# Job ordering in the attention schedule, routing step timing, and matmul order in the expert front loop

A Trainium2 kernel in raw Bass, reviewed for correctness before it was run.

## The reference

~~~python
import numpy as np
import jax
import jax.numpy as jnp
def _softmax(x, axis=-1):
    return jax.nn.softmax(x, axis=axis)
def _gelu(x):
    return jax.nn.gelu(x, approximate=True)
def _silu(x):
    return jax.nn.silu(x)
def _sigmoid(x):
    return jax.nn.sigmoid(x)
def _layernorm(x, axis=-1, eps=1e-05):
    m = jnp.mean(x, axis=axis, keepdims=True)
    v = jnp.var(x, axis=axis, keepdims=True)
    return (x - m) / jnp.sqrt(v + eps)
def _scatter_add(tgt, idx, src, axis=0):
    return tgt.at[idx].add(src)
def _segment_sum(src, seg, n):
    return jax.ops.segment_sum(src, seg, n)
kernel_name = 'mk_xattn_ffn_d2_seqx_r4_72fc23'
def setup_inputs(seed: int=0):
    np.random.seed(seed)
    _w = jnp.asarray
    def _rec_inputs():
        import jax
        import jax.numpy as jnp
        _rk = jax.random.key(seed)
        x = 7.22e-05 + 1 * jax.random.normal(jax.random.fold_in(_rk, 1), (4, 512, 256), jnp.float32)
        _lenS = 512 - jax.random.randint(jax.random.fold_in(_rk, 7), (4,), 0, max(1, 512 // 4) + 1, jnp.int32)
        _lenS2 = 512 - jax.random.randint(jax.random.fold_in(_rk, 8), (4,), 0, max(1, 512 // 4) + 1, jnp.int32)
        _ctx_1024P = jax.random.normal(jax.random.fold_in(_rk, 11), (4, 16, 256), jnp.float32)
        _ctx_1024c = jax.random.dirichlet(jax.random.fold_in(_rk, 511), 0.3 * jnp.ones((16,), jnp.float32), (4, 512))
        _ctx_1024t = jnp.einsum('bsk,bkd->bsd', _ctx_1024c, _ctx_1024P)
        _ctx_1024t = _ctx_1024t * jax.lax.rsqrt(jnp.mean(jnp.square(_ctx_1024t)) + 1e-12) * 0.953939
        ctx_1024 = 4.13588e-05 + 0.999923 * (_ctx_1024t + 0.3 * jax.random.normal(jax.random.fold_in(_rk, 611), (4, 512, 256), jnp.float32))
        return (x, ctx_1024)
    x, ctx_1024 = _rec_inputs()
    def _L0_xattn_setup():
        import jax, jax.numpy as jnp
        import numpy as np
        import math
        D_MODEL = 256
        N_HEADS = 16
        D_K = D_MODEL // N_HEADS
        B, L = (4, 512)
        def _heads(x):
            b, l, _ = x.shape
            return x.reshape(b, l, N_HEADS, D_K).transpose(0, 2, 1, 3)
        key = jax.random.key(seed)
        ks = jax.random.split(key, 11)
        s = 1.0 / math.sqrt(D_MODEL)
        inp = {'queries': jax.random.normal(ks[0], (B, L, D_MODEL), jnp.float32), 'keys': jax.random.normal(ks[1], (B, L, D_MODEL), jnp.float32), 'values': jax.random.normal(ks[2], (B, L, D_MODEL), jnp.float32), 'Wq': jax.random.normal(ks[3], (D_MODEL, D_MODEL), jnp.float32) * s, 'bq': jax.random.normal(ks[4], (D_MODEL,), jnp.float32) * s, 'Wk': jax.random.normal(ks[5], (D_MODEL, D_MODEL), jnp.float32) * s, 'bk': jax.random.normal(ks[6], (D_MODEL,), jnp.float32) * s, 'Wv': jax.random.normal(ks[7], (D_MODEL, D_MODEL), jnp.float32) * s, 'bv': jax.random.normal(ks[8], (D_MODEL,), jnp.float32) * s, 'Wo': jax.random.normal(ks[9], (D_MODEL, D_MODEL), jnp.float32) * s, 'bo': jax.random.normal(ks[10], (D_MODEL,), jnp.float32) * s}
        return inp
    _L0_xattn_all = _L0_xattn_setup()
    _L0_xattn_in = {k: v for k, v in _L0_xattn_all.items() if k in ('Wq', 'bq', 'Wk', 'bk', 'Wv', 'bv', 'Wo', 'bo')}
    del _L0_xattn_all
    def _L0_ffn_setup():
        import jax, jax.numpy as jnp
        import numpy as np
        B, T, H = (2, 512, 256)
        I = 1024
        HEADS = 4
        RET = 128
        NUM_EXPERTS = 1024
        NUM_KEYS = 64
        K = 8
        key = jax.random.key(seed)
        ks = jax.random.split(key, 7)
        return {'hidden_states': jax.random.normal(ks[0], (B, T, H), jnp.float32), 'W_up': jax.random.normal(ks[1], (I, H), jnp.float32) * 0.02, 'W_down': jax.random.normal(ks[2], (H, I), jnp.float32) * 0.02, 'W_q': jax.random.normal(ks[3], (HEADS * RET, H), jnp.float32) * 0.02, 'keys': jax.random.normal(ks[4], (HEADS, NUM_KEYS, 2, RET // 2), jnp.float32) * 0.02, 'down_embed': jax.random.normal(ks[5], (NUM_EXPERTS, H), jnp.float32) * 0.02, 'up_embed': jax.random.normal(ks[6], (NUM_EXPERTS, H), jnp.float32) * 0.02}
    _L0_ffn_all = _L0_ffn_setup()
    _L0_ffn_in = {k: v for k, v in _L0_ffn_all.items() if k in ('W_up', 'W_down', 'W_q', 'keys', 'down_embed', 'up_embed')}
    del _L0_ffn_all
    def _L1_xattn_setup():
        import jax, jax.numpy as jnp
        import numpy as np
        BETA = 256
        NUM_HEADS = 16
        NORM = (BETA // NUM_HEADS) ** (-0.5)
        key = jax.random.key(seed)
        ks = jax.random.split(key, 6)
        B, N = (4, 512)
        D_in_q = D_in_k = D_in_v = 256
        D_out_k = D_out_v = 256
        q = jax.random.normal(ks[0], (B, N, D_in_q), dtype=jnp.float32)
        k = jax.random.normal(ks[1], (B, N, D_in_k), dtype=jnp.float32)
        v = jax.random.normal(ks[2], (B, N, D_in_v), dtype=jnp.float32)
        Wq = jax.random.normal(ks[3], (D_out_k, D_in_q), dtype=jnp.float32) * D_in_q ** (-0.5)
        Wk = jax.random.normal(ks[4], (D_out_k, D_in_k), dtype=jnp.float32) * D_in_k ** (-0.5)
        Wv = jax.random.normal(ks[5], (D_out_v, D_in_v), dtype=jnp.float32) * D_in_v ** (-0.5)
        return {'q': q, 'k': k, 'v': v, 'Wq': Wq, 'Wk': Wk, 'Wv': Wv}
    _L1_xattn_all = _L1_xattn_setup()
    _L1_xattn_in = {k: v for k, v in _L1_xattn_all.items() if k in ('Wq', 'Wk', 'Wv')}
    del _L1_xattn_all
    def _L1_ffn_setup():
        import jax, jax.numpy as jnp
        import numpy as np
        E = 8
        K = 2
        C = 256
        F = 512
        EPS = 1e-05
        key = jax.random.key(seed)
        ks = jax.random.split(key, 6)
        x = jax.random.normal(ks[0], (2, 256, C), dtype=jnp.float32)
        ln_gamma = 1.0 + 0.02 * jax.random.normal(ks[1], (C,), dtype=jnp.float32)
        ln_beta = 0.02 * jax.random.normal(ks[2], (C,), dtype=jnp.float32)
        gate_w = jax.random.normal(ks[3], (E, C), dtype=jnp.float32) / np.sqrt(C)
        w1 = jax.random.normal(ks[4], (E, F, C), dtype=jnp.float32) / np.sqrt(C)
        w2 = jax.random.normal(ks[5], (E, C, F), dtype=jnp.float32) / np.sqrt(F)
        return {'x': x, 'ln_gamma': ln_gamma, 'ln_beta': ln_beta, 'gate_w': gate_w, 'w1': w1, 'w2': w2}
    _L1_ffn_all = _L1_ffn_setup()
    _L1_ffn_in = {k: v for k, v in _L1_ffn_all.items() if k in ('ln_gamma', 'ln_beta', 'gate_w', 'w1', 'w2')}
    del _L1_ffn_all
    return {'x': x, 'ctx_1024': ctx_1024, 'L0_xattn_Wq': _L0_xattn_in['Wq'], 'L0_xattn_bq': _L0_xattn_in['bq'], 'L0_xattn_Wk': _L0_xattn_in['Wk'], 'L0_xattn_bk': _L0_xattn_in['bk'], 'L0_xattn_Wv': _L0_xattn_in['Wv'], 'L0_xattn_bv': _L0_xattn_in['bv'], 'L0_xattn_Wo': _L0_xattn_in['Wo'], 'L0_xattn_bo': _L0_xattn_in['bo'], 'L0_ffn_W_up': _L0_ffn_in['W_up'], 'L0_ffn_W_down': _L0_ffn_in['W_down'], 'L0_ffn_W_q': _L0_ffn_in['W_q'], 'L0_ffn_keys': _L0_ffn_in['keys'], 'L0_ffn_down_embed': _L0_ffn_in['down_embed'], 'L0_ffn_up_embed': _L0_ffn_in['up_embed'], 'L1_xattn_Wq': _L1_xattn_in['Wq'], 'L1_xattn_Wk': _L1_xattn_in['Wk'], 'L1_xattn_Wv': _L1_xattn_in['Wv'], 'L1_ffn_ln_gamma': _L1_ffn_in['ln_gamma'], 'L1_ffn_ln_beta': _L1_ffn_in['ln_beta'], 'L1_ffn_gate_w': _L1_ffn_in['gate_w'], 'L1_ffn_w1': _L1_ffn_in['w1'], 'L1_ffn_w2': _L1_ffn_in['w2']}
def reference(x, ctx_1024, L0_xattn_Wq, L0_xattn_bq, L0_xattn_Wk, L0_xattn_bk, L0_xattn_Wv, L0_xattn_bv, L0_xattn_Wo, L0_xattn_bo, L0_ffn_W_up, L0_ffn_W_down, L0_ffn_W_q, L0_ffn_keys, L0_ffn_down_embed, L0_ffn_up_embed, L1_xattn_Wq, L1_xattn_Wk, L1_xattn_Wv, L1_ffn_ln_gamma, L1_ffn_ln_beta, L1_ffn_gate_w, L1_ffn_w1, L1_ffn_w2):
    import jax
    import jax.numpy as jnp
    def _L0_xattn_ref(queries, keys, values, Wq, bq, Wk, bk, Wv, bv, Wo, bo):
        import jax, jax.numpy as jnp
        import numpy as np
        import math
        D_MODEL = 256
        N_HEADS = 16
        D_K = D_MODEL // N_HEADS
        B, L = (4, 512)
        def _heads(x):
            b, l, _ = x.shape
            return x.reshape(b, l, N_HEADS, D_K).transpose(0, 2, 1, 3)
        Q = _heads(queries @ Wq.T + bq)
        K = _heads(keys @ Wk.T + bk)
        V = _heads(values @ Wv.T + bv)
        scores = jnp.einsum('bhqd,bhkd->bhqk', Q, K) / math.sqrt(D_K)
        t = jnp.arange(L, dtype=scores.dtype)
        time_bias = -0.1 * jnp.abs(t[None, :] - t[:, None])
        attn = jax.nn.softmax(scores + time_bias[None, None], axis=-1)
        out = jnp.einsum('bhqk,bhkd->bhqd', attn, V)
        out = out.transpose(0, 2, 1, 3).reshape(queries.shape[0], L, D_MODEL)
        return out @ Wo.T + bo
    def _L0_ffn_ref(hidden_states, W_up, W_down, W_q, keys, down_embed, up_embed):
        import jax, jax.numpy as jnp
        import numpy as np
        B, T, H = (2, 512, 256)
        I = 1024
        HEADS = 4
        RET = 128
        NUM_EXPERTS = 1024
        NUM_KEYS = 64
        K = 8
        b, t, hd = hidden_states.shape
        h, nk, _, n = keys.shape
        q = jnp.einsum('btd,ed->bte', hidden_states, W_q)
        q = q.reshape(b, t, 2, h, n).transpose(2, 0, 1, 3, 4)
        sim = jnp.einsum('pbthn,hkpn->pbthk', q, keys)
        scores_xy, idx_xy = jax.lax.top_k(sim, K)
        sx, sy = (scores_xy[0], scores_xy[1])
        ix, iy = (idx_xy[0], idx_xy[1])
        all_scores = (sx[..., :, None] + sy[..., None, :]).reshape(b, t, h, K * K)
        all_idx = (ix[..., :, None] * nk + iy[..., None, :]).reshape(b, t, h, K * K)
        scores, pk = jax.lax.top_k(all_scores, K)
        indices = jnp.take_along_axis(all_idx, pk, axis=-1)
        de = down_embed[indices]
        ue = up_embed[indices]
        w = jax.nn.silu(jnp.einsum('btd,bthkd->bthk', hidden_states, de) * jax.nn.softmax(scores, axis=-1))
        experts_states = jnp.einsum('bthk,bthkd->btd', w, ue)
        dense = jnp.einsum('bti,di->btd', jax.nn.silu(jnp.einsum('btd,id->bti', hidden_states, W_up)), W_down)
        return dense + experts_states
    def _L1_xattn_ref(q, k, v, Wq, Wk, Wv):
        import jax, jax.numpy as jnp
        import numpy as np
        BETA = 256
        NUM_HEADS = 16
        NORM = (BETA // NUM_HEADS) ** (-0.5)
        qp = jax.nn.relu(jnp.einsum('bnd,od->bno', q, Wq))
        kp = jax.nn.relu(jnp.einsum('bnd,od->bno', k, Wk))
        vp = jax.nn.relu(jnp.einsum('bnd,od->bno', v, Wv))
        B, N, D = qp.shape
        dh = D // NUM_HEADS
        qh = qp.reshape(B, N, NUM_HEADS, dh)
        kh = kp.reshape(B, N, NUM_HEADS, dh)
        vh = vp.reshape(B, N, NUM_HEADS, vp.shape[-1] // NUM_HEADS)
        E = NORM * jnp.einsum('bqhd,bkhd->bhqk', qh, kh)
        A = jax.nn.softmax(E, axis=-1)
        out = jnp.einsum('bhqk,bkhd->bqhd', A, vh)
        return out.reshape(B, N, -1)
    def _L1_ffn_ref(x, ln_gamma, ln_beta, gate_w, w1, w2):
        import jax, jax.numpy as jnp
        import numpy as np
        E = 8
        K = 2
        C = 256
        F = 512
        EPS = 1e-05
        B, T, Cc = x.shape
        xf = x.reshape(-1, Cc)
        mu = jnp.mean(xf, axis=-1, keepdims=True)
        var = jnp.var(xf, axis=-1, keepdims=True)
        rn = (xf - mu) * jax.lax.rsqrt(var + EPS) * ln_gamma + ln_beta
        logits = rn @ gate_w.T
        probs = jax.nn.softmax(logits, axis=-1)
        rw, sel = jax.lax.top_k(probs, K)
        comb = jnp.sum(jax.nn.one_hot(sel, E, dtype=xf.dtype) * rw[..., None], axis=1)
        h = jax.nn.gelu(jnp.einsum('nc,efc->enf', xf, w1), approximate=False)
        y = jnp.einsum('enf,ecf->enc', h, w2)
        out = jnp.einsum('enc,ne->nc', y, comb)
        return out.reshape(B, T, Cc)
    x = x + _L0_xattn_ref(_layernorm(x, axis=-1), ctx_1024, ctx_1024, L0_xattn_Wq, L0_xattn_bq, L0_xattn_Wk, L0_xattn_bk, L0_xattn_Wv, L0_xattn_bv, L0_xattn_Wo, L0_xattn_bo)
    x = x + _L0_ffn_ref(_layernorm(x, axis=-1), L0_ffn_W_up, L0_ffn_W_down, L0_ffn_W_q, L0_ffn_keys, L0_ffn_down_embed, L0_ffn_up_embed)
    x = x + _L1_xattn_ref(_layernorm(x, axis=-1), ctx_1024, ctx_1024, L1_xattn_Wq, L1_xattn_Wk, L1_xattn_Wv)
    x = x + _L1_ffn_ref(_layernorm(x, axis=-1), L1_ffn_ln_gamma, L1_ffn_ln_beta, L1_ffn_gate_w, L1_ffn_w1, L1_ffn_w2)
    return x
_drawn_inputs = setup_inputs
def setup_inputs(seed=0):
    import zlib
    import numpy as np
    out = dict(_drawn_inputs(seed))
    spreads = {}
    factors = {'L0_xattn_bq': 3.164,
     'L0_xattn_bk': 200.0,
     'L0_ffn_W_q': 8.0,
     'L0_ffn_keys': 8.0,
     'L0_ffn_down_embed': 4.575,
     'L0_ffn_up_embed': 5.056,
     'L1_ffn_ln_gamma': 29.244,
     'L1_ffn_ln_beta': 25.209}
    for name, (base, spread) in spreads.items():
        noise = np.random.default_rng([zlib.crc32(name.encode()), seed]).standard_normal(out[name].shape)
        drawn = base * np.exp(spread * noise) if base else spread * noise
        out[name] = jnp.asarray(drawn.astype(out[name].dtype))
    for name, factor in factors.items():
        out[name] = (out[name] * factor).astype(out[name].dtype)
    return out
~~~

## The kernel before

This version passed the check below.

Parts that the change does not touch are left out, as marked.

~~~python
from collections import Counter, namedtuple
from contextlib import ExitStack
import numpy as np
import concourse.bass as bass
from concourse import mybir
ALU = mybir.AluOpType
ACT = mybir.ActivationFunctionType
AX = mybir.AxisListType.X
F32 = mybir.dt.float32
F32R = mybir.dt.float32r
F16 = mybir.dt.float16
U32 = mybir.dt.uint32
P = 128
B, T, D = 4, 512, 256
TT, KC = T // P, D // P
H, DH = 16, 16
HG = 4
NG = H // HG
NU = NG * TT
NPAIR = H // 2
SCALE = DH ** -0.5
BIAS, UNITS = 0.1, 10
HALF = 64
BROW = 3 * DH
NB = 2 * TT
MROW = (BROW + NB, BROW)
LEAD = 7
LASTU = B * NU
JBANK = (0, 1, 7)
AHEAD = (0, 1, 7, 2, 3, 4)
EARLY = (0, 1, 3, 2, 4, 5)
LAST = (7, 6)
OBANK = 6
FF = 1024
FC = FF // P
NE = 1024
EC = NE // P
RH, NK, RD = 4, 64, 64
NX = NE // NK
YK = NK // 2
DELTA = 2.0 ** -22
NTL = B * TT
FRONT, YBANK = 6, 7
RING, KEEP = 3, (3, 3, 2, 3)
ME, MF = 8, 512
MC = MF // P
EPS = 1e-5
SEED, NEWTON = 0x5F3759DF, 3
NTOK = B * T
CAP = NTOK
NTILE = (2 * NTOK - ME) // P + ME
XROWS = ME * CAP + NTILE * P
XW = D + ME + 2
EW = 4 * MC * D
TAB = {"expert": (0, ME), "upto": (ME, (ME - 1) * ME), "tile": (ME + (ME - 1) * ME, NTILE)}
# ... lines 56 to 58 left out
NTAB = sum(TAB["token"])
def shape_constants():
    k = np.arange(T)
    rows = np.zeros((NB + 1, 2, T), np.float32)
    for c in range(TT):
        here = (k // P == c)
        rows[2 * c, 0] = np.where(here, -1, 0)
        rows[2 * c + 1, 0] = np.where(here, k - P * c, 0)
        rows[2 * c, 1] = np.where(here, 0, np.abs(k - P * c))
        rows[2 * c + 1, 1] = np.sign(k // P - c)
    rows[NB, 0] = 1
    i = np.arange(P)
    sel = np.zeros((2 * NK, 2, NX, YK), np.float32)
    for j in range(2):
        for y in range(YK):
            sel[YK * j + y, j, :, y] = 1
        for x in range(NX):
            sel[NK + x, j, x, :] = 1
    low = np.stack([(i % HALF) // DH == part for part in (1, 2)], 1).astype(np.float32)
    e = np.arange(ME)
    tab = np.zeros((P, NTAB), np.float32)
    def put(name, value):
        at, n = TAB[name]
        tab[:, at:at + n] = value
    put("expert", e)
    put("upto", (e[None, :] <= e[:-1, None]).reshape(-1))
    put("tile", np.arange(NTILE))
    put("row", i[:, None])
    put("base", CAP * e)
    put("token", P * np.arange(B * TT)[None, :] + i[:, None])
    return {
        "c_tab": tab, "c_before": (i[:, None] < i[None, :]).astype(np.float16),
        "c_ident": np.eye(P, dtype=np.float32),
        "c_dist": np.abs(i[:, None] - i[None, :]).astype(np.float32),
        "c_rows": rows, "c_low": low,
        "c_sel": sel.reshape(2 * NK, -1),
    }
Job = namedtuple("Job", "n kind b i by done bank after")
EMPTIED_BY_ACT = ("xt", "v", "on", "gt", "wr", "gb")
PREPARE = {-22: ("xt", 0), -21: ("xt", 1), -20: ("k", 0), -17: ("k", 1), -16: ("q", 0), -15: ("q", 1), -13: ("v", 0), -12: ("v", 1)}
PREPARE_SECOND = {-16: ("k", 0), -15: ("k", 1), -14: ("xt", 0), -13: ("xt", 1), -12: ("q", 0), -11: ("q", 1), -10: ("v", 0), -9: ("v", 1)}
FINISH = {21: ("on", 0), 22: ("on", 1), 23: ("wo", 0), 24: ("wo", 1)}
ROUTE = {25: ("gt", 0), 26: ("gt", 1), 27: ("gl", 0), 31: ("rk", 0)}
FIRST = (("xt", 0), ("xt", 1), ("k", 0), ("k", 1), ("q", 0))
START = {-3: ("q", 1), 8: ("wr", 0), 9: ("wr", 1), 13: ("gb", 0)}
MORE = {0: 6, 1: 6, 2: 6, 3: 5, 4: 5, 5: 5, 6: 5, 7: 5, 8: 5}
AHEAD_B = {57: ("nx", 0), 58: ("ns", 0), 59: ("ns", 1), 60: ("nt", 0), 61: ("nt", 1), 62: ("nx", 1)}
SPLIT_OUT = (8, 15, 20, 27, 32, 39, 44, 51)
LOAD_RAW = (15, 16, 22, 28, 34, 40)
BUSY = {LASTU + 5: 2, LASTU + 13: 3}
STEPS = (range(-HG, LASTU + 9), range(-HG, LASTU + 18))
PREPARE_1 = {-18: ("k", 0), -17: ("k", 1), -14: ("xt", 0), -13: ("xt", 1), -12: ("q", 0), -11: ("q", 1), -10: ("v", 0), -9: ("v", 1)}
PREPARED = ((None, PREPARE_1, PREPARE, PREPARE), (None, PREPARE_SECOND, PREPARE, PREPARE))
STACKS = (None, 10, 12, 12)
NEXT_CTX = ((2, -9), (-HG, -9))
def attention_jobs():
    n, count, table, at, turn, last = 0, {"a": 0, "d": 0}, [], {}, Counter(), {}
    for L in range(2):
        steps = {}
        def add(U, kind, b, i):
            nonlocal n
            by = "a" if kind in EMPTIED_BY_ACT else "d"
            count[by] += 1
            if L == 0 and U != "first" and U > LASTU:
                banks = LAST
            else:
                banks = AHEAD if L == 0 and U != "first" and U < 0 else EARLY if L and U < 0 else JBANK
            bank = banks[turn[banks] % len(banks)]
            turn[banks] += 1
            job = Job(n, kind, b, i, by, count[by], bank, last.get(bank))
            at[L, kind, b, i] = last[bank] = job
            steps.setdefault(U, []).append(job)
            n += 1
        steps["first"] = []
        scored = 0
        for kind, i in FIRST if L == 0 else ():
            add("first", kind, 0, i)
        for U in STEPS[L]:
            steps.setdefault(U, [])
            extra = []
            for b in range(B):
                prepare = PREPARED[L][b]
                if b and U - NU * b in prepare:
                    extra.append((prepare[U - NU * b][0], b, prepare[U - NU * b][1]))
                late = (FINISH, ROUTE)[L]
                if U - NU * b in late:
                    extra.append((late[U - NU * b][0], b, late[U - NU * b][1]))
            if L == 0 and U in START:
                extra.append((START[U][0], 0, START[U][1]))
            if L == 0 and U in AHEAD_B:
                extra.append((AHEAD_B[U][0], 0, AHEAD_B[U][1]))
            more = MORE.get(U, 4)
            scores = [("s", n // (4 * NU), n % (4 * NU)) for n in range(scored, min(scored + more, 4 * LASTU))]
            scored += more
            for kind, b, i in scores[:2] + extra + scores[2:]:
                add(U, kind, b, i)
            if U >= 6 and U % 4 == 2 and U - 6 < LASTU:
                add(U, "ot", (U - 6) // NU, (U - 6) % NU // 4)
            if U == -1:
                if L == 0:
                    add(U, "v", 0, 0)
                add(U, "m", 0, 0)
                if L == 0:
                    add(U, "v", 0, 1)
            if U == 2:
                add(U, "m", 0, 1)
            if U % 4 == 1 and 1 < U < LASTU - 3:
                add(U, "m", (U + 3) // NU, (U + 3) % NU // 4)
        table.append(steps)
    return table, at, n, count
def front_order():
    order = []
    for s in range(NTL + 3):
        if 0 <= s - 3 < NTL:
            order += [("at", s - 3, 0), ("at", s - 3, 1)]
        if s + 2 < NTL:
            order.append(("sim", s + 2, 0))
        if s % 2 and (s + 3) // 2 < NTL // 2:
            order.append(("xt", (s + 3) // 2, 0))
        if s in (13, 14):
            order.append(("k", 0, s - 13))
        if s == 15:
            order += [("v", 0, 0), ("v", 0, 1), ("cx", 0, 0), ("cx", 0, 1), ("q", 0, 0), ("q", 0, 1)]
        if 2 <= s + 1 < NTL:
            order.append(("T", s + 1, 0))
    return order
def ring_order():
    order = []
    for s in range(NTL + 1):
        if s < NTL:
            order += [("S", s, h) for h in range(RH)]
        if s:
            order.append(("ff", s - 1, 0))
    return order
# ... lines 193 to 200 left out
def build(nc, a, out):
    ctx = ExitStack()
    with ctx:
        sb = lambda name, shape, dt=F32: ctx.enter_context(nc.sbuf_tensor(name, shape, dt))
        sem = lambda name: ctx.enter_context(nc.semaphore(name))
        rows = nc.dram_tensor("qk_rows", (2, B, 4, 3, P, T), F32, kind="Internal").ap()
        xg = nc.dram_tensor("expert_rows", (XROWS, XW), F32, kind="Internal").ap()
        yg = nc.dram_tensor("expert_out", (2 * NTOK, D), F32, kind="Internal").ap()
        wx = nc.dram_tensor("expert_weights_split", (ME, P, EW), F32, kind="Internal").ap()
# ... lines 210 to 250 left out
        eb = lambda name, shape, dt=F32: early.enter_context(nc.sbuf_tensor(name, shape, dt))
# ... lines 252 to 263 left out
        with ExitStack() as first:
            wst = first.enter_context(nc.sbuf_tensor("wst", [P, 2, EW], F32R))
# ... lines 266 to 355 left out
        ps = ctx.enter_context(nc.psum_tensor("ps", [P, 8, 512], F32))
# ... lines 357 to 397 left out
        NQK, NW, NLATE, NCI = 2, 6, 9, 2
# ... lines 399 to 405 left out
        def _(sp):
# ... lines 407 to 427 left out
            def load_stacks(L, b, g):
                if b:
                    sp.wait_ge(s_st, 2 * (LASTU * L + NU * (b - 1) + 4 * g + 3) + 2)
                if g == 0:
                    sp.wait_ge(s_dw, rows_out(B * L + b + 1))
# ... lines 433 to 463 left out
            def attention(L):
                for U in STEPS[L]:
                    for b in range(B):
                        u = U - NU * b
                        if u + 2 in (0, 4, 8, 12) and (L or U + 2):
                            load_max(L, b, (u + 2) // 4)
# ... lines 470 to 532 left out
            for i in range(3):
                sp.wait_ge(s_yo[i], 16 * len(range(i, NTILE, 3)))
            for b in range(B):
                for i in range(2):
# ... lines 537 to 542 left out
        def _(pool):
# ... lines 544 to 648 left out
            for U in range(LASTU):
# ... lines 650 to 667 left out
                if U in (45, 46):
                    add_bo(U - 43)
                e, part = divmod(U - 5, 6)
                if 0 <= e < ME:
                    if part == 0:
# ... lines 673 to 748 left out
                    own(pool.tensor_tensor(half, flat(rs3), flat(rs3), ALU.mult))
                    own.wait()
                    own(pool.tensor_tensor(half, half, flat(vv), ALU.mult))
                    own.wait()
                    own(pool.tensor_scalar(half, half, -0.5, 1.5, ALU.mult, ALU.add))
                    own.wait()
                    own(pool.tensor_tensor(flat(rs3), flat(rs3), half, ALU.mult))
                    own.wait()
                pool.sem_inc(s_rs3, 1)
            def norm3(b):
                pool.wait_ge(s_rs3, b + 1)
                if b >= 2:
                    pool.wait_ge(s_sent[b % 2], 16 * 2 * TT)
                for t in range(TT):
                    pool.tensor_scalar(pay[:, b % 2, t, 0:D], x_tok[:, b, t, :], mv3[:, t, 0:1], rs3[:, 0, t:t + 1],
                                       ALU.subtract, ALU.mult).then_inc(s_ln3, 1)
            def send_rows(b, blocks):
                pool.wait_ge(s_ln3, TT * (b + 1))
                pool.wait_ge(s_rows, b + 1)
                pool.wait_ge(s_zero, 64)
                for t in blocks:
                    for s in range(2):
                        pool.indirect_dma_start(xg, bass.IndirectOffsetOnAxis(ap=rowi[:, b, s, t:t + 1], axis=0), pay[:, b % 2, t, :], None,
                                                bounds_check=XROWS - 1, oob_is_err=False).then_inc(s_sent[b % 2], 16)
            norm(1, 1)
            for U in STEPS[1]:
                if U >= 6 and U % 4 == 2 and U - 6 < LASTU - 4:
                    b, g = divmod((U - 6) // 4, NG)
                    cols = slice(64 * g, 64 * g + 64)
                    pool.wait_ge(s_jd, at[1, "ot", b, g].done)
                    pool.tensor_tensor(x_tok[:, b, :, cols], x_tok[:, b, :, cols], on[:, :, cols], ALU.add).then_inc(s_res, 1)
                if U == 2:
                    rstd2_newton(2, 4)
                if U in (7, 23):
                    norm(1, 2 + (U - 7) // NU)
                b, part = divmod(U - 21, NU)
                if 0 <= b < B - 1 and part == 0:
                    ln3_newton(b)
                    norm3(b)
                b, part = divmod(U - 33, NU)
                if 0 <= b < B - 1 and part < TT:
                    send_rows(b, (part,))
                if b == B - 1:
                    norm3(b)
                    send_rows(b, range(TT))
                if U in range(11, 27, 2):
                    if U == 11:
                        pool.wait_ge(s_rowin, 16 * 2)
                    load_expert((U - 11) // 8, (U - 11) // 2 % 4)
                if U in range(41, 57, 2):
                    if U == 41:
                        pool.wait_ge(s_job, at[1, "v", B - 1, 1].n + 1)
                        pool.wait_ge(s_dw, rows_out(2 * B))
                    load_expert(2 + (U - 41) // 8, (U - 41) // 2 % 4)
            for j in range(NTILE):
                if j == 0:
                    pool.wait_ge(s_tile, 1)
                pool.wait_ge(s_meta, j + 1)
                pool.wait_ge(s_y, j + 1)
                pool.indirect_dma_start(yg, bass.IndirectOffsetOnAxis(ap=dest[:, j:j + 1], axis=0), yo[:, j % 3, :], None,
                                        bounds_check=2 * NTOK - 1, oob_is_err=False).then_inc(s_yo[j % 3], 16)
        @block.scalar
        def _(act):
            for dst, src in ((wk[0][:], kcut(a["wk0"])), (bqk[:, 1, :], a["bk"])):
                act.dma_start(dst, src).then_inc(s_wk, 16)
            for dst, src in ((wq[0][:], kcut(a["wq0"])), (bqk[:, 0, :], a["bq"]), (wv[0][:], kcut(a["wv0"]))):
                act.dma_start(dst, src).then_inc(s_wqk, 16)
            def empty(L, job):
                act.wait_ge(s_job, job.n + 1)
                src = ps[:, job.bank, :]
                if job.kind == "xt":
                    act.copy(xnT[:, job.i, :], src).then_inc(s_ja, 1)
                if job.kind == "on":
                    if L == 0 and job.b == B - 1 and job.i == 0:
                        act.wait_ge(s_top, 2)
                    act.copy(xnT[:, job.i, :], src).then_inc(s_ja, 1)
                if job.kind == "nx":
                    if job.i == 0:
                        act.wait_ge(s_dw, rows_out(B))
                    act.copy(xst[job.i][:, 0].rearrange("p k t -> p (k t)"), src).then_inc(s_bh, 1)
                if job.kind == "nt":
                    act.copy(turned[job.i][:, 0], src).then_inc(s_bh, 1)
                if job.kind == "gt":
                    act.copy(xnT3[:, job.i, :], src).then_inc(s_ja, 1)
                if job.kind == "wr":
# ... lines 834 to 859 left out
            def attention(L):
# ... lines 861 to 869 left out
                for U in STEPS[L]:
# ... lines 871 to 880 left out
                    if U >= 5 and U % 4 == 1 and U - 5 < LASTU:
                        n = (Ug - 5) // 4
                        act.wait_ge(s_pv, 4 * n + 4)
                        if U > 5:
                            act.wait_ge(s_job, at[L, "ot", (U - 9) // NU, (U - 9) % NU // 4].n + 1)
                        act.copy(oT[:], ps[:, OBANK, :]).then_inc(s_oT, 1)
                    if L == 0 and U == LASTU + 1:
# ... lines 888 to 899 left out
                    if L == 0 and U == 24:
                        act.copy(one_row[0:1, 0, :].rearrange("p (a t) -> p a t", t=P), ones[0:1, :].unsqueeze(1).broadcast_to([1, T // P, P])).then_inc(s_one, 1)
                    if L == 1 and U >= 30 and U % NU == 14 and U < 30 + LASTU:
                        act.wait_ge(s_gm, (U - 30) // NU + 1)
                        act.activation(ee[:], lg2[:], ACT.Exp).then_inc(s_ge, 1)
                    for half in range(2):
# ... lines 906 to 911 left out
                        if half == 0:
                            for job in table[L][U]:
                                if job.kind in ("xt", "k", "q", "v", "on", "gt", "wr", "gb", "nx", "nt"):
                                    empty(L, job)
            def first_pairs(kind):
# ... lines 917 to 1070 left out
        def _(pe):
# ... lines 1072 to 1078 left out
            def products(dst, lhs, rhs, first, last):
                for i, j in ((0, 0), (0, 1), (1, 0)):
                    ins = pe.matmul(dst, lhs(i), rhs(j), start=(first and i == j == 0), stop=(last and i == 1))
                return ins
            def extra(L, job, part):
                b, i = job.b, job.i
                dst = ps[:, job.bank, :]
                if part == 0:
                    bank_free(job)
                if job.kind in ("xt", "on", "gt") and part == 0:
                    src = {"xt": xn, "on": on, "gt": x_tok[:, b]}[job.kind]
                    if job.kind == "on":
                        pe.wait_ge(s_jd, at[L, "ot", b, NG - 1].done)
                    for t in range(TT):
                        if job.kind == "xt" and i == 0:
                            pe.wait_ge(s_ln if b else s_ln0, TT * ((B - 1) * L + b - 1 if b else L) + t + 1)
                        if job.kind == "gt" and i == 0 and t == 0:
                            pe.wait_ge(s_res, NG * (b + 1))
                        ins = pe.transpose(dst[:, t * P:(t + 1) * P], src[:, t, i * P:(i + 1) * P], ident[:])
                    ins.then_inc(s_job, 1)
                if job.kind == "gl" and part == 0:
                    pe.wait_ge(s_ja, at[1, "gt", b, 1].done)
                    for t in range(TT):
                        for k in range(KC):
# ... lines 1103 to 1133 left out
                if job.kind == "nt" and part == 0:
# ... lines 1135 to 1137 left out
                    ins.then_inc(s_job, 1)
                if job.kind == "rk" and part == 0:
                    pe.wait_ge(s_pick, b + 1)
                    for t in range(TT + 1):
# ... lines 1142 to 1163 left out
            def score(L, job):
                v, i = divmod(job.i, 4)
                pair, t, s = v // 2, 2 * (v % 2) + i // 2, i % 2
                if v % 4 == 0 and i == 0:
# ... lines 1168 to 1174 left out
            def scores_by_key(L, U, half):
                b, u = divmod(U, NU)
                g, c = divmod(u, TT)
                n = NG * (B * L + b) + g
                if c == 0 and half == 0:
# ... lines 1180 to 1187 left out
            def values(L, U):
                b, u = divmod(U, NU)
                g, c = divmod(u, TT)
                Ug = LASTU * L + U
                if L == 0:
# ... lines 1193 to 1225 left out
            def attention(L):
# ... lines 1227 to 1239 left out
                for job in table[L]["first"]:
                    if job.kind == "k" and job.i == 1:
                        pe.wait_ge(s_conv, 2)
                        pe.wait_ge(s_wqk, 16 * 3)
                        pe.wait_ge(s_ja, at[0, "xt", 0, 1].done)
                        first_pairs("q")
                    for part in range(2):
                        extra(L, job, part)
                if L:
                    pe.wait_ge(s_rowin, 16 * 2)
                for U in STEPS[L]:
                    if L and U == 0:
                        for bank in EARLY[2:]:
                            emptied_by(last_ahead(1, bank))
                    if L and U in BUSY:
                        keep_busy(BUSY[U])
                    if L == 0 and U == LASTU + 1:
                        pe.wait_ge(s_e, 2 * LASTU)
                        pe.wait_ge(s_sel, 2)
                        logits(0, 0)
                        logits(0, 1)
                    if L == 0 and U == LASTU + 4:
                        for bank in (0, 1):
                            emptied_by(max(job for job in at.values() if job.n < at[0, "ot", B - 1, NG - 1].n and job.bank == bank))
                        hidden(0)
                        logits(0, 2)
                        logits(0, 3)
                    if L == 0 and U == 0:
                        for bank in AHEAD[3:]:
                            emptied_by(last_ahead(0, bank))
                    jobs = table[L][U]
                    around = [job for job in jobs if L == 0 and U == -1 and job.kind == "v"]
                    scores = [job for job in jobs if job.kind == "s"]
                    extras = [job for job in jobs if job not in around and job.kind in ("xt", "k", "q", "v", "on", "wo", "gt", "gl", "rk", "wr", "gb", "nx", "ns", "nt")]
                    keys = 0 <= U < LASTU
                    if keys:
                        scores_by_key(L, U, 0)
                    if L and U == 0:
                        pe.wait_ge(s_x2, NTL // 2)
                    for job in scores[0:1]:
                        score(L, job)
                    for job in scores[1:2]:
                        score(L, job)
                    for job in extras:
                        extra(L, job, 0)
                        extra(L, job, 1)
                    if keys:
                        scores_by_key(L, U, 1)
                    for job in scores[2:]:
                        score(L, job)
                    if L and U < 0:
                        finish_part(NTL - 2, U + HG)
                    for job in around[0:1]:
                        for part in range(2):
                            extra(L, job, part)
                    if 1 <= U <= LASTU:
                        values(L, U - 1)
                    for job in jobs:
                        if job.kind == "ot":
                            turn_out(L, job)
                        if job.kind == "m":
                            turn_max(L, job)
                    if L and U == -1:
                        finish_tile(NTL - 1)
                    for job in around[1:2]:
                        for part in range(2):
                            extra(L, job, part)
            def front_free(item):
                n = front[item]
                if n:
                    pe.wait_ge(s_fe, n)
                    kind, m, _ = order6[n - 1]
                    if kind == "xt":
                        pe.wait_ge(*x_split(m))
                    if kind == "T":
                        pe.wait_ge(*t_split(m))
                    if kind in "kq":
                        pe.wait_ge(s_pre, {"k": 1, "q": 3}[kind] + order6[n - 1][2])
            def pair_free(item):
                i = pairs[item]
                if i >= 2:
                    kind, m, h = order4[i - 2]
                    pe.wait_ge(*((s_fs, m + 1) if kind == "ff" else (s_pm, RH * m + h + 1)))
                return ps[:, 2 + 2 * (i % 2):4 + 2 * (i % 2), :]
            def turn_norm(p):
                front_free(("xt", p, 0))
                pe.wait_ge(s_n1, 2 * p + 2)
                for k in range(KC):
# ... lines 1328 to 1337 left out
            def turn_sim(n):
# ... lines 1339 to 1342 left out
                ins.then_inc(s_front, 1)
            def hidden(n):
                pe.wait_ge(s_wl, 1)
                pe.wait_ge(*x_split(n // 2))
# ... lines 1347 to 1396 left out
                    ins.then_inc(s_fd, 1)
            attention(0)
            pe.wait_ge(s_late, 16 * 8)
            def finish_part(n, part):
                if part < 2:
                    turn_weights(n, part)
                    ff_down(n, part)
                if part == 2:
                    add_experts(n, range(EC))
            def finish_tile(n):
                for part in range(3):
                    finish_part(n, part)
            def first_projection(kind, i):
                front_free((kind, 0, i))
                w, src = (wk, ctxT[:, 0]) if kind == "k" else (wq, xnT)
                if kind == "k" and i == 0:
                    pe.wait_ge(s_ctx[0], 16 * 3)
                if kind == "q" and i == 0:
                    pe.wait_ge(s_fe, front["cx", 0, 1] + 1)
                for k in range(KC):
                    ins = pe.matmul(ps[:, FRONT, :], w[1][:, k, i * P:(i + 1) * P], src[:, k, :], start=(k == 0), stop=(k == KC - 1))
                ins.then_inc(s_front, 1)
            def first_values(i):
                front_free(("v", 0, i))
                for h in range(2):
                    t = 2 * i + h
                    for k in range(KC):
                        ins = pe.matmul(ps[:, FRONT, h * D:(h + 1) * D], ctxT[:, 0, k, t * P:(t + 1) * P], wv[1][:, k, :], start=(k == 0), stop=(k == KC - 1))
                ins.then_inc(s_front, 1)
            def first_xt(i):
                front_free(("cx", 0, i))
                pe.wait_ge(s_cn, 2 * i + 2)
                for k in range(KC):
                    for t in range(2):
                        ins = pe.transpose(ps[:, FRONT, k * 2 * P + t * P:k * 2 * P + (t + 1) * P], xnb[:, t, k * P:(k + 1) * P], ident[:])
                ins.then_inc(s_front, 1)
            for s in range(NTL):
                y = s - 3
                if s:
                    logits(s, 0)
                    logits(s, 1)
                    hidden(s)
                if y >= 0:
                    turn_weights(y, 0)
                    ff_down(y, 0)
                    turn_weights(y, 1)
                    ff_down(y, 1)
                    add_experts(y, range(0, 3))
                if s == 15:
                    first_values(0)
                if s:
                    logits(s, 2)
                if s == 0:
                    pe.wait_ge(s_jd, at[0, "wo", B - 1, 1].done)
                if s + 2 < NTL:
                    similarity(s + 2)
                if s == 15:
                    first_values(1)
                if y >= 0:
                    add_experts(y, range(3, 6))
                if s:
                    logits(s, 3)
                if s % 2 and (s + 3) // 2 < NTL // 2:
                    turn_norm((s + 3) // 2)
                if s in (13, 14):
                    first_projection("k", s - 13)
                if s == 15:
                    first_xt(0)
                if y >= 0:
                    add_experts(y, range(6, EC))
                if s == 15:
                    first_xt(1)
                if s:
                    ff_up(s - 1)
                if 2 <= s + 1 < NTL:
                    turn_sim(s + 1)
                if s == 15:
                    first_projection("q", 0)
                    first_projection("q", 1)
            ff_up(NTL - 1)
            finish_tile(NTL - 3)
# ... lines 1478 to 1526 left out
        def _(dve):
# ... lines 1528 to 1556 left out
            def empty(L, job):
# ... lines 1558 to 1560 left out
                if job.kind == "s":
                    v, r = divmod(i, 4)
                    n = NG * (B * L + b) + v // 4
                    col = 8 * (r % 2) + 4 * (v // 2 % 2) + 2 * (v % 2) + r // 2
# ... lines 1565 to 1585 left out
                if job.kind == "ot":
# ... lines 1587 to 1595 left out
                    if (L, b, i) == (1, B - 1, NG - 1):
                        cols = slice(64 * i, 64 * i + 64)
                        dve.wait_ge(s_jd, job.done)
                        dve.tensor_tensor(x_tok[:, b, :, cols], x_tok[:, b, :, cols], on[:, :, cols], ALU.add).then_inc(s_res, 1)
                if job.kind == "gl":
                    gate_logits(job, src)
                if job.kind == "rk":
                    place_tokens(job, src)
                if job.kind == "wo":
# ... lines 1605 to 1608 left out
            def attention(L):
# ... lines 1610 to 1618 left out
                for U in STEPS[L]:
# ... lines 1620 to 1629 left out
                    if L == 0 and U == -1:
                        batch_stats(3)
                        root_seed(rstd[:, 1:B, :].rearrange("p b t -> p (b t)"), mv[:, 1:B, :, 1], root[:, 0, TT:B * TT]).then_inc(s_lnv, 1)
                    b, part = divmod(U - 26, NU)
                    if L == 0 and 0 <= b < 3 and part in (0, 1):
                        if part == 0:
                            dve.wait_ge(s_jd, at[0, "wo", b, 1].done)
                        stats(TT * b, x_tok[:, b], range(2 * part, 2 * part + 2))
                        if part:
                            moments(TT * b, mv1[:, TT * b:TT * (b + 1)])
                    if L == 0 and U == 50:
                        own_wait(root_seed(rstd1[:, 0:TT], mv1[:, 0:TT, 1], root[:, 0, 0:TT]))
                    if L == 0 and 51 <= U < 51 + NEWTON:
                        own_wait(root_round(rstd1[:, 0:TT]))
                    if L == 0 and U in (54, 57):
                        norm1_first((U - 54) // 3)
                    if L == 0 and U in (59, 61):
                        top8((U - 59) // 2)
                    if L == 0 and U == LASTU:
                        root_seed(rstd1[:, TT:3 * TT], mv1[:, TT:3 * TT, 1], root[:, 0, 0:2 * TT]).then_inc(s_v1, 1)
                    if L == 0 and U == LASTU + 1:
                        dve.wait_ge(s_wh, 1)
                        dve.tensor_tensor(downs[1], wdown_e[:], downs[0].bitcast(F32), ALU.subtract).then_inc(s_wl, 1)
                    if L == 0 and U == LASTU + 4:
                        mask(0, 0)
                        mask(0, 1)
                        times_hidden(0, 0)
                        mask(0, 2)
                        times_hidden(0, 1)
                        norms8(0)
                        mask(0, 3)
                        times_hidden(0, 2)
                        times_hidden(0, 3)
                    b, part = divmod(U - 19, NU)
                    if L == 1 and 0 <= b < B:
                        if part in (0, 1):
                            dve.wait_ge(s_res, NG * (b + 1))
                            stats(0, x_tok[:, b], range(2 * part, 2 * part + 2))
                        if part == 1:
                            ln3_variance(b)
                        if part == 2:
                            ln3_root(b)
                        if part == 9:
                            gate_top(b)
                        if part == 10:
                            gate_index(b)
                        if part == 11:
                            gate_pick(b)
                        if part == 12:
                            gate_weights(b)
                        if part == 13:
                            place_rows(b)
            def first_pairs(kind):
                which = int(kind == "k")
                dve.wait_ge(s_fb, 16 * 2)
                dve.wait_ge(s_crow, 2 - which)
                if kind == "q":
                    dve.wait_ge(s_conv, 3)
                for e in range(2):
                    n = 2 * (1 - which) + e
                    dve.wait_ge(s_fpl, n + 1)
                    for s in range(2):
                        r = slice(HALF * s, HALF * s + BROW)
                        dve.scalar_tensor_tensor(out=(sk if which else sq)[r, e, :], in0=ps[r, 2 + n, :], scalar=bfirst[r, which, 0, e:e + 1],
                                                 in1=first_high[r, n, :].bitcast(F32), op0=ALU.add, op1=ALU.subtract).then_inc(s_fp, 1)
            def norm1_first(p):
                dve.wait_ge(s_job, at[0, "xt", B - 1, 1].n + 1)
                dve.wait_ge(s_jd, at[0, "wo", 0, 1].done)
                for t in range(2 * p, 2 * p + 2):
                    dve.tensor_scalar(xnb_first[p][:, t % 2, :], x_tok[:, 0, t, :], mv1[:, t, 0:1], rstd1[:, t:t + 1], ALU.subtract, ALU.mult).then_inc(s_n1, 1)
            def top8(n):
                r = n % RING
                if n >= 2:
                    dve.wait_ge(s_cl, n - 1)
                dve.wait_ge(*(s_jd, at[0, "ns", 0, n].done) if n < 2 else (s_fe, front["sim", n, 0] + 1))
                sim = simcat[n % 2].rearrange("p (h s k) -> p h s k", h=RH, s=2)
                for h in range(RH):
                    for s in range(2):
                        own(dve.max(sxy[:, r, h, s, :], sim[:, h, 1 - s]))
                own.wait()
                own(dve.tensor_tensor(s64[:, n % 2], sxy[:, r, :, 0, :].unsqueeze(3).broadcast_to([P, RH, 8, 8]),
                                      sxy[:, r, :, 1, :].unsqueeze(2).broadcast_to([P, RH, 8, 8]), ALU.add))
                own(dve.tensor_reduce(mag[:], sxy[:, r].rearrange("p h s j -> p h (s j)"), AX, ALU.add, apply_absolute_value=True))
                for h in range(RH):
                    own(dve.max_index(ix8[:, h, :], sxy[:, r, h, 0, :], sim[:, h, 1]))
                own.wait()
                for h in range(RH):
                    own(dve.max(v8[:, r, h, :], s64[:, n % 2, h].rearrange("p i j -> p (i j)")))
                own(dve.tensor_scalar(ixg[:, r], ix8[:], float(NX), None, ALU.is_ge))
                both = sxy[:, r].rearrange("p h s j -> p (h s) j")
# ... lines 1720 to 1768 left out
            def gate_top(b):
# ... lines 1770 to 1773 left out
                dve.tensor_tensor(lg2[:], lg[:], mx8[:, :, 0:1].broadcast_to([P, TT, ME]), ALU.subtract).then_inc(s_gm, 1)
            def gate_index(b):
                for t in range(TT):
                    own(dve.max_index(mi8[:, t, :], mx8[:, t, :], lg[:, t, :]))
                own.wait()
                own(dve.tensor_copy(two_e[:], mi8[:, :, 0:2].rearrange("p t i -> p i t")))
            def gate_pick(b):
                own.wait()
                for i in range(2):
# ... lines 1783 to 1807 left out
            def tile_tables():
                per_tile = lambda v, n: v.unsqueeze(1).broadcast_to([P, NTILE, n])
                per_e = lambda v, n: v.unsqueeze(2).broadcast_to([P, NTILE, n])
                dve.wait_ge(s_jd, at[1, "rk", B - 1, 0].done)
                own_wait(dve.tensor_tensor(cnt[:], base[:], col("base"), ALU.subtract))
                own_wait(dve.tensor_scalar(cnti[:], cnt[:], float(P - 1), None, ALU.add))
# ... lines 1814 to 2020 left out
def kernel(**inputs):
# ... lines 2022 to 2025 left out
    aps = {k: nc.dram_tensor("in_" + k, v.shape, mybir.dt.from_np(v.dtype), kind="ExternalInput").ap() for k, v in arrays.items()}
    out = nc.dram_tensor("out", (B, T, D), F32, kind="ExternalOutput").ap()
# ... lines 2028 to 2031 left out
~~~

## The change

The change shortens stalls in a hand-scheduled two-layer kernel. In the steps that issue more than four score jobs, projection and transpose jobs move behind all but the last two scores, so the scores run ahead. In layer 1 the gating stages on the Vector engine are merged into two steps, the rank job moves from step 31 to step 29, and Pool sends the routed rows two steps earlier. In the feed-forward front loop, `hidden(s)` is issued ahead of the first two `logits` groups.

~~~diff
--- before.py
+++ after.py
@@ -97,9 +97,9 @@
 EMPTIED_BY_ACT = ("xt", "v", "on", "gt", "wr", "gb")
 PREPARE = {-22: ("xt", 0), -21: ("xt", 1), -20: ("k", 0), -17: ("k", 1), -16: ("q", 0), -15: ("q", 1), -13: ("v", 0), -12: ("v", 1)}
 PREPARE_SECOND = {-16: ("k", 0), -15: ("k", 1), -14: ("xt", 0), -13: ("xt", 1), -12: ("q", 0), -11: ("q", 1), -10: ("v", 0), -9: ("v", 1)}
 FINISH = {21: ("on", 0), 22: ("on", 1), 23: ("wo", 0), 24: ("wo", 1)}
-ROUTE = {25: ("gt", 0), 26: ("gt", 1), 27: ("gl", 0), 31: ("rk", 0)}
+ROUTE = {25: ("gt", 0), 26: ("gt", 1), 27: ("gl", 0), 29: ("rk", 0)}
 FIRST = (("xt", 0), ("xt", 1), ("k", 0), ("k", 1), ("q", 0))
 START = {-3: ("q", 1), 8: ("wr", 0), 9: ("wr", 1), 13: ("gb", 0)}
 MORE = {0: 6, 1: 6, 2: 6, 3: 5, 4: 5, 5: 5, 6: 5, 7: 5, 8: 5}
 AHEAD_B = {57: ("nx", 0), 58: ("ns", 0), 59: ("ns", 1), 60: ("nt", 0), 61: ("nt", 1), 62: ("nx", 1)}
@@ -149,9 +149,10 @@
                 extra.append((AHEAD_B[U][0], 0, AHEAD_B[U][1]))
             more = MORE.get(U, 4)
             scores = [("s", n // (4 * NU), n % (4 * NU)) for n in range(scored, min(scored + more, 4 * LASTU))]
             scored += more
-            for kind, b, i in scores[:2] + extra + scores[2:]:
+            cut = len(scores) - 2 if more > 4 else 2
+            for kind, b, i in scores[:cut] + extra + scores[cut:]:
                 add(U, kind, b, i)
             if U >= 6 and U % 4 == 2 and U - 6 < LASTU:
                 add(U, "ot", (U - 6) // NU, (U - 6) % NU // 4)
             if U == -1:
@@ -784,9 +785,9 @@
                 b, part = divmod(U - 21, NU)
                 if 0 <= b < B - 1 and part == 0:
                     ln3_newton(b)
                     norm3(b)
-                b, part = divmod(U - 33, NU)
+                b, part = divmod(U - 31, NU)
                 if 0 <= b < B - 1 and part < TT:
                     send_rows(b, (part,))
                 if b == B - 1:
                     norm3(b)
@@ -1277,16 +1278,17 @@
                     if L and U == 0:
                         pe.wait_ge(s_x2, NTL // 2)
                     for job in scores[0:1]:
                         score(L, job)
-                    for job in scores[1:2]:
+                    cut = len(scores) - 2 if L == 0 and U in MORE else 2
+                    for job in scores[1:cut]:
                         score(L, job)
                     for job in extras:
                         extra(L, job, 0)
                         extra(L, job, 1)
                     if keys:
                         scores_by_key(L, U, 1)
-                    for job in scores[2:]:
+                    for job in scores[cut:]:
                         score(L, job)
                     if L and U < 0:
                         finish_part(NTL - 2, U + HG)
                     for job in around[0:1]:
@@ -1432,11 +1434,11 @@
                 ins.then_inc(s_front, 1)
             for s in range(NTL):
                 y = s - 3
                 if s:
+                    hidden(s)
                     logits(s, 0)
                     logits(s, 1)
-                    hidden(s)
                 if y >= 0:
                     turn_weights(y, 0)
                     ff_down(y, 0)
                     turn_weights(y, 1)
@@ -1670,15 +1672,12 @@
                         if part == 2:
                             ln3_root(b)
                         if part == 9:
                             gate_top(b)
+                            gate_index(b)
+                            gate_pick(b)
                         if part == 10:
-                            gate_index(b)
-                        if part == 11:
-                            gate_pick(b)
-                        if part == 12:
                             gate_weights(b)
-                        if part == 13:
                             place_rows(b)
             def first_pairs(kind):
                 which = int(kind == "k")
                 dve.wait_ge(s_fb, 16 * 2)
~~~

## The check

The check is the build for the chip, then a run in the instruction-level simulator with its race detector on. The run must end, and the outputs must be finite and agree with the reference within bounds. The ways it can end:

A. it passes
B. a data race: two accesses to the same memory (SBUF, PSUM or DRAM) that nothing orders, a PSUM bank conflict among them
C. a semaphore race: a wait that different increments can meet, or an increment or clear that is not ordered with a wait and can change what the wait sees
D. deadlock or hang: instructions wait on each other for ever, whether the build finds the cycle, the simulator stops, or the run times out
E. NaN or inf turns up in an output or on the way
F. wrong values: finite, but they differ from the reference by more than the check allows
G. a read of memory that was never written or still holds another tile's data, or an access out of bounds
H. the build refuses the kernel: no space, an operand or instruction that the hardware rules do not allow, or a check of the builder such as low-precision accumulation
I. the chip stops the program with an error

## The review, before the run

**Job numbers on `s_job` (least trusted).** Consumers wait by table number, as in `act.wait_ge(s_job, job.n + 1)`, and `n` counts every kind of job, scores included. The Tensor queue must therefore issue jobs exactly in table order.

- The table now uses `cut = len(scores) - 2 if more > 4 else 2`. Here `more = MORE.get(U, 4)` has no test on `L`.
- The Tensor side uses `cut = len(scores) - 2 if L == 0 and U in MORE else 2`.
- For L = 0 the two agree. For L = 1 they differ at U = 0 to 8 wherever an extra exists.
- `PREPARED[1][1]` is `PREPARE_SECOND`, with keys -16 to -9. For b = 1 that puts one extra at each of U = 0 to 7.

Take L = 1, U = 0, with first job number N:

- Table: s0 N, s1 N+1, s2 N+2, s3 N+3, k0 N+4, s4 N+5, s5 N+6.
- Tensor issue order: s0, s1, k0, s2, s3, s4, s5.
- The wait for s2 is `s_job >= N+3`. The third increment now comes from k0, not s2.

The Vector engine is thus released to read s2's bank before or while the Tensor engine writes s2 there. Nothing orders that read with that write. `bank_free` for s2 covers only the previous tenant of the bank. The Trainium skill's PSUM page says a Tensor write and a Vector access to one bank and quadrant at the same time is a collision that the hardware does not arbitrate. At U = 2, 3, 6 and 7 ACT's `xt` and `v` jobs are shifted too, while the scores stay early.

No deadlock follows from this swap. JBANK rotates three banks. k0 is index 4 and needs index 1 (s1) emptied; s4 needs s2, which is emptied early; s5 needs s3. All can proceed. At U = 3 to 7 the extra is index 3 and needs s0.

**Pool send for the last batch.** `b, part = divmod(U - 31, NU)` is followed by `if b == B - 1:` with no test on `part`.

- `STEPS[1]` is `range(-4, 82)`, so the last U is 81.
- With 33, b = 3 occurred once, at U = 81. With 31 it occurs at U = 79, 80 and 81.
- `norm3(3)` and `send_rows(3, range(TT))` therefore run three times.
- The guard in `norm3` is `s_sent[b % 2] >= 16 * 2 * TT`, or 128. Batch 1's sends have already met it.
- The second `norm3` rewrites `pay[:, 1]` while batch 3's first indirect DMAs may still be reading it.
- The repeated scatters rewrite the same `xg` rows with no wait between them. The skill's DMA page says two DMAs on one queue are not ordered.
- `s_ln3` and `s_sent[1]` overshoot. This is a second, later data race.

**Gating steps.** `gate_pick` is at U = 28+16b, and the Tensor `rk` at 29+16b waits for `s_pick`, so the order holds. `gate_weights` at 29+16b needs ACT's Exp at U = 30+16b. ACT gets there from Tensor work of step 29 and `s_gm` of step 28, which closes no cycle provided the step's jobs are emptied before the gating code. `place_rows` now shares the step with `rk`. It follows `place_tokens` if the hidden job loop precedes the gating code, as the listing suggests. For b = 3 the steps 76 to 78 fit inside the range.

**`hidden(s)` before `logits(s, 0)`.** `hidden(s)` presumably needs `times_hidden(s-1, 3)`. In the visible prologue that follows `mask(0, 3)` and needs no later logits. A hang would need the hidden Vector loop to place it after `mask(s, 0)`, which seems unlikely. `pair_free` order is unchanged.

**Layer 0 order.** Extras at U = 2 to 8 follow the same cut on both sides, and the `around` values are untouched. Safe.

**Shapes, dtypes, space.** No operand, allocation or dtype changes. PSUM banks were written before, so stale reads are finite. A wrong maximum might even leave the softmax nearly right, but the unordered access remains.

Chances: A 2%, B 82%, C 4%, D 7%, E 1%, F 2%, G 1%, H 0%, I 1%.

Forecast: B.

## The result

The version failed with a data race.

~~~text
PsumBankConflict: PSUM bank conflict (core 0): DVE READ(ps) and the earlier PE WRITE(ps) both use PSUM bank 7, partitions 0-31, and nothing orders them: the earlier instruction is PE instruction #2502 and engine DVE is only synchronized with PE instructions through #2499. Two engines may not access one 2048-byte PSUM bank within the same 32-partition quadrant at the same time, reads included and whether or not their bytes overlap (here partitions 0-127 on PE and 0-127 on DVE): the bank is one single-ported RAM per partition and the hardware does not arbitrate. On trn2 the NEFF runs to completion and NRT reports TRAINIUM_NC_ERROR_TYPE_PSUM_COLLISION (NRT_EXEC_COMPLETED_WITH_ERR, code 1004), a colliding read can return corrupted data and a colliding Activation or DVE write is mostly dropped; measured for every pairing of a PE write, an Activation read or write and a DVE read or write in one block, clean across quadrants and across banks. Order the two with a semaphore wait, or put them on different banks. (neuron-cc's scheduler fences such pairs, in a pass concourse does not run; Tile serializes the accesses to each PSUM bank.)
Prior Instruction I-8220 :  PE Matmult wait:S[job_emptied_dve]>=318 out=[dt.float32@ps_set+3584:[[4096, 128], [1, 512]]] in=[dt.float32r@sk_set+1024:[[4096, 48], [1, 512]], dt.float32r@sq_set+1152:[[4096, 48], [1, 128]]] start_tensor_calc=True stop_tensor_calc=True tile_size=(64, 128) tile_position=(0, 0)  update:S[job_psum]++1
Current Instruction I-16239 : DVE TensorReduce wait:S[job_psum]>=365 out=[dt.float32@negmax_set+17:[[32, 128], [1, 1]]] in=[dt.float32@ps_set+3584:[[4096, 128], [1, 512]]] op=AluOpType.max axis=AxisListType.X negate=True  update:S[job_emptied_dve]++1
~~~

## The repair

A later version passed the same check. Against the failing version:

~~~diff
--- before.py
+++ after.py
@@ -783,19 +783,19 @@
                 if U in (7, 23):
                     norm(1, 2 + (U - 7) // NU)
                 b, part = divmod(U - 21, NU)
                 if 0 <= b < B - 1 and part == 0:
                     ln3_newton(b)
                     norm3(b)
                 b, part = divmod(U - 31, NU)
                 if 0 <= b < B - 1 and part < TT:
                     send_rows(b, (part,))
-                if b == B - 1:
+                if b == B - 1 and part == 0:
                     norm3(b)
                     send_rows(b, range(TT))
                 if U in range(11, 27, 2):
                     if U == 11:
                         pool.wait_ge(s_rowin, 16 * 2)
                     load_expert((U - 11) // 8, (U - 11) // 2 % 4)
                 if U in range(41, 57, 2):
                     if U == 41:
                         pool.wait_ge(s_job, at[1, "v", B - 1, 1].n + 1)
@@ -1273,19 +1273,19 @@
                     scores = [job for job in jobs if job.kind == "s"]
                     extras = [job for job in jobs if job not in around and job.kind in ("xt", "k", "q", "v", "on", "wo", "gt", "gl", "rk", "wr", "gb", "nx", "ns", "nt")]
                     keys = 0 <= U < LASTU
                     if keys:
                         scores_by_key(L, U, 0)
                     if L and U == 0:
                         pe.wait_ge(s_x2, NTL // 2)
                     for job in scores[0:1]:
                         score(L, job)
-                    cut = len(scores) - 2 if L == 0 and U in MORE else 2
+                    cut = len(scores) - 2 if U in MORE else 2
                     for job in scores[1:cut]:
                         score(L, job)
                     for job in extras:
                         extra(L, job, 0)
                         extra(L, job, 1)
                     if keys:
                         scores_by_key(L, U, 1)
                     for job in scores[cut:]:
                         score(L, job)
~~~

## Which parts matter

Each of these was run through the same check:

- only the part of the repair at lines 792 to 792 (from `if b == B - 1:`) of the failing version: failed with a data race, as before
- only the part of the repair at lines 1282 to 1282 (from `cut = len(scores) - 2 if L == 0 and U in MORE else 2`) of the failing version: failed with a data race ("RaceCondition: Single-core race (core 0) / WRITE(pay) without proper synchronization with prior op READ(pay) that updates rows_sent1 to 160, but this WRITE only waited on rows_sent1 >= 128. The prior op is SDMA packets on SWDGE queue 0 (qPoolDynamic) engines 0,1,2,3,4,5,6,7,8,9,10,11,12,13,14,15 (#79 on engine 0). / Prior Instruction I-2173 :  PL DMACopy out=[dt.float32@expert_rows_set:[[266, 21376], [1, 266]]] in=[dt.float32@pay_set+1064:[[2128, 128], [1, 266]], dt.uint32@rowi_set+28:[[32, 128], [1, 1]], R[Pool_val_21375_2171]] queue=qPoolDynamic mode=C")

## Why

**The cause.** The job table and the Tensor engine split the scores around the extras by two different tests. The table uses `cut = len(scores) - 2 if more > 4 else 2`, in which `more = MORE.get(U, 4)` ignores the layer. The Tensor engine uses `cut = len(scores) - 2 if L == 0 and U in MORE else 2`. In layer 1, at steps 0 to 7, each step has one extra from `PREPARE_SECOND`, and the two orders differ.

**Counting to the message.**

- Layer 0 adds 345 jobs: 256 scores, 5 first jobs, 24 from `PREPARED`, 16 from `FINISH`, 4 from `START`, 6 from `AHEAD_B`, 16 `ot`, 16 `m` and 2 `v`. They take numbers 0 to 344.
- Layer 1 steps -4 to -1 add 16 scores and one `m`, numbers 345 to 361.
- At step 0 the table gives s0 362, s1 363, s2 364, s3 365, k0 366, s4 367, s5 368.
- The Tensor engine issues s0, s1, k0, s2, s3, s4, s5.

The Vector engine empties s2 after `s_job` reaches 364 + 1 = 365, which is the printed `wait:S[job_psum]>=365`. Before step 0 the count is 362, and s0, s1 and k0 bring it to 365. The wait can therefore pass on k0, before s2 has been written.

The bank agrees. 318 layer-0 jobs drew from `JBANK`, a multiple of three, so s0, s1 and s2 get banks 0, 1 and 7. `EARLY` has no bank 7, so the previous job there is the last `wo` of layer 0. That is the 318th job that the table counts for the Vector engine (345 less 27 counted for ACT), which matches `wait:S[job_emptied_dve]>=318`. The prior instruction is thus s2's own matmul. The operand offsets fit score 18 (pair 2, t = 1, s = 0).

**The second fault.** With `b, part = divmod(U - 31, NU)` and steps up to 81, b = 3 holds at steps 79, 80 and 81. The bare `if b == B - 1:` runs `norm3` and `send_rows` three times. The guard in `norm3` asks only for 16 × 2 × 4 = 128 on `s_sent[1]`, which batch 1 supplied. The rewrite of `pay[:, 1]` is then not ordered after batch 3's own sends. The part run names one of these: offset 1064 is slot 1, `rowi_set+28` is b = 3, s = 1, t = 0, and its count is 160.

**The repair.** Dropping `L == 0` makes both tests agree, since every value in `MORE` exceeds 4 and every other step uses 4. Issue order is table order again. Adding `and part == 0` runs the last batch's send once, at step 79. Both are cures, because the lacking order now exists or the repeated write is gone.

The runs show both are needed. The Pool line alone left the failure as before. The cut line alone moved it to the `pay` race. The earlier `rk`, the merged gating steps and the moved `hidden(s)` stay unchanged in the passing version, so they are not the cause of the failure. The earlier `send_rows` stays too, but its new offset is what made the bare `if b == B - 1:` run three times.

**Not settled.** The matmuls between #2499 and #2502 fall partly in left-out lines. They fit k0's last matmul, then `scores_by_key`, then s2. No run shows whether steps 1 to 7 would collide too, though their order was equally wrong.

## On a chip

The first fault can do harm on a chip. The Trainium skill's PSUM page says that a matmul and a Vector access to one bank and quadrant at the same time raise an error, and that colliding readers mostly get wrong data; and by the code, a read that comes wholly earlier takes whatever the bank held before. For the repeated Pool send, the code suggests the rewritten rows hold the same values, and nothing shown says whether harm would follow.

## The review in hindsight

The review chose the right letter and the right place. The deciding step was to set `more > 4` beside `L == 0 and U in MORE`, find the layer-1 steps where an extra exists, and write out both orders for L = 1, U = 0. Its line "The third increment now comes from k0, not s2" is the mechanism in the tool message; with N = 362 its wait for s2 becomes the printed 365.

It also found the Pool fault by taking `range(-4, 82)` to its last step and seeing b = 3 at 79, 80 and 81 against a guard of 128. The run with only the cut line repaired shows that race, with the same 128. Its findings that the gating steps and the `hidden(s)` move were safe are borne out by the passing version, which keeps them. Its point that the repeated scatters also rewrite the same `xg` rows with no wait between them is not shown as a race by any run. No real flaw shows in the result.

## What to carry to other kernels

When consumers wait on one counter by job number, a producer that issues jobs in another order than the one that assigned the numbers can let a wait pass before its own job is done. If a change edits the ordering rule in both the table and the issuing engine, compare the two conditions for every layer and write out both orders for one step where they could differ. When a step offset moves earlier inside a loop with a fixed end, count how often each guarded branch now runs: a branch that ran once only because the loop ended may run again, and an old semaphore threshold may already be met and so not hold it back.
